# A change to a kernel

A Trainium2 kernel in Tile for eight cores. Each change is traced through the code before it is run; then its result is given, and at the end why.

## The inputs

From the reference program:

~~~python
kernel_name = 'mk_macaron_d2_jaxref_r8_f95d7f'
~~~

The reference program's inputs, by name, type and shape, before any split over the cores:

~~~text
L0_attn_x: bfloat16 [32, 256, 128]
L0_attn_Wq: bfloat16 [128, 128]
L0_attn_bq: bfloat16 [128]
L0_attn_Wd: bfloat16 [128, 32]
L0_attn_bd: bfloat16 [32]
L0_attn_Wu: bfloat16 [32, 256]
L0_attn_bu: bfloat16 [256]
L0_attn_Wo: bfloat16 [128, 128]
L0_attn_bo: bfloat16 [128]
L0_ffn_weight: bfloat16 [128, 128]
L0_ffn_aux_weight1: bfloat16 [128, 128]
L0_ffn_aux_weight2: bfloat16 [128, 128]
L0_ffn_bias: bfloat16 [128]
L1_attn_Q: bfloat16 [64, 128, 16]
L1_attn_K: bfloat16 [64, 128, 16]
L1_attn_V: bfloat16 [64, 128, 16]
L1_attn_W: bfloat16 [128, 64, 16]
L1_ffn_w_freq_real: bfloat16 [128, 128]
L1_ffn_w_freq_imag: bfloat16 [128, 128]
L1_ffn_bias: bfloat16 [128]
~~~

## The kernel

This version passes the check below. Lines that stand in the diff are not repeated here, as marked.

~~~python
import numpy as np
import concourse.bass as bass
from concourse import mybir
AF = mybir.ActivationFunctionType
OP = mybir.AluOpType
BF = mybir.dt.bfloat16
# ... lines 7 to 13 stand in the diff
def _consts():
    import ml_dtypes
    bf = ml_dtypes.bfloat16
    n = np.arange(128)
# ... lines 18 to 27 stand in the diff
def kernel(tc, ins, outs):
    nc = tc.nc
# ... lines 30 to 77 stand in the diff
        nc.sync.dma_start(out=qk[64:128, :], in_=ins["L1_attn_K"][:, :, :].rearrange("q d h -> q (d h)"))
        v2 = wp.tile([128, 2048], BF, name="v2")
        vflat = ins["L1_attn_V"][:, :, :].rearrange("q d h -> q (d h)")
        nc.sync.dma_start(out=v2[0:64, :], in_=vflat)
# ... lines 82 to 114 stand in the diff
            k.wkv = sb("wkv", [128, 2, 16, 8])
            k.bkv = sb("bkv", [128, 2, 16, 8])
            nc.vector.tensor_copy(k.wkv[:], p2[:, 0:256].rearrange("p (h two e) -> p two h e", two=2, e=8))
            nc.vector.tensor_tensor(
                k.bkv[:].rearrange("p two h e -> p h two e"),
                p2[:, 256:512].rearrange("p (h two e) -> p h two e", two=2, e=8),
# ... lines 121 to 132 stand in the diff
            nc.tensor.matmul(p[:, 0:256], lhsT=wi[:], rhs=sc, start=False, stop=True)
            ab = sb("ab", [128, 256])
            nc.scalar.copy(ab[:], p[:, 0:256])
            p2 = mmtile("p_m")
            nc.tensor.matmul(p2[:, 0:128], lhsT=ab[:, 0:128], rhs=C, start=True, stop=False)
            nc.tensor.matmul(p2[:, 0:128], lhsT=ab[:, 128:256], rhs=S, start=False, stop=True)
            k.m1 = sb("m1", [128, 128])
            nc.vector.tensor_scalar(k.m1[:], p2[:, 0:128], 1.0 / 128.0, None, op0=OP.mult)
# ... lines 141 to 152 stand in the diff
                for i in range(8):
# ... lines 154 to 315 stand in the diff
                        nc.tensor.matmul(
                            p[:], lhsT=xT[:, t * 128 : (t + 1) * 128], rhs=k.wvT[:, jj * 512 : (jj + 1) * 512],
                            start=True, stop=True,
                        )
# ... lines 320 to 352 stand in the diff
                        r = slice(64 * a, 64 * a + 64)
                        o = pS[:, a, 0:256] if kt == 0 else pS[:, a, 256:384]
                        nc.tensor.matmul(
                            o, lhsT=kT[r, j, kt * 128 : (kt + 1) * 128], rhs=qT[r, j, kt * 128 : 256],
                            start=True, stop=True,
                        )
                pt = ptp.tile([128, 2, 384], BF, name="pt")
                nc.scalar.activation(pt[:], pS[:, :, 0:384], AF.Exp, scale=1.0 / 128.0)
                dv = pt[:].rearrange("p a (g e) -> p a g e", e=128)[:, :, 0:3:2, :]
                nc.gpsimd.affine_select(
# ... lines 363 to 384 stand in the diff
                    n = 128 * (t + 1)
                    p = mmtile("p_s")
                    nc.tensor.matmul(
                        p[:, 0:n], lhsT=qT[r, j, t * 128 : (t + 1) * 128], rhs=kT[r, j, 0:n], start=True, stop=True
                    )
                    sm = wk.tile([128, 256], F32, name="sm")
                    nc.vector.tensor_tensor(sm[:, 0:n], p[:, 0:n], causal[:, 256 - n : 256], op=OP.add)
                    mx = wk.tile([128, 1], F32, name="mx")
# ... lines 393 to 399 stand in the diff
                    nc.vector.reciprocal(rz[:], z[:])
                    pT = mmtile("p_eT", (128, 256), BF)
                    for c in range(t + 1):
                        nc.tensor.transpose(pT[:, c * 128 : (c + 1) * 128], e[:, c * 128 : (c + 1) * 128], ident)
                    eT = wk.tile([128, 256], BF, name="eT")
                    nc.vector.tensor_copy(eT[:, 0:n], pT[:, 0:n])
                    py = mmtile("py_s", tag="y")
                    for c in range(t + 1):
                        nc.tensor.matmul(
                            py[:, 0:64], lhsT=eT[:, c * 128 : (c + 1) * 128], rhs=va[:, c, h, 0:64],
# ... lines 410 to 460 stand in the diff
~~~

## The check

Each version is built for the chip and then run in the instruction-level simulator with its race detector on. The run must end, and the outputs must be finite and agree with the reference within bounds. A version can fail by a data race, a semaphore race, a deadlock, NaN or inf, wrong values, a read of memory that it has not written, or a refusal by the build. The simulator fills memory that was never written with NaN and refuses most reads of bytes that still belong to an earlier tile. Tile gives a tile its slot at its first write; tiles of one tag take their slots in the order in which the code first writes them, while other ready work may be reordered; a deadlock over slots is found when the kernel is built.

## Change 1, to the kernel above

~~~diff
--- before.py
+++ after.py
@@ -7,7 +7,7 @@
 F32 = mybir.dt.float32
 I32 = mybir.dt.int32
 PSUM = bass.MemoryType.PSUM
-NB, H = 4, 16
+NB, H, GB = 4, 16, 2
 GROUPS = [list(range(8))]
 def input_shard_spec():
     return {"L0_attn_x": (("core_a", "core_b", "hbm"), None, None)}
@@ -18,10 +18,11 @@
     ang = 2.0 * np.pi * ((n[:, None] * n[None, :]) % 128) / 128.0
     c, s = np.cos(ang), np.sin(ang)
     ident = np.eye(128)
+    center = ident - 1.0 / 128.0
     onesk = np.full((128, 128), 1.0 / 128.0)
+    cc, scn = c @ center, s @ center
     blk = (n[:, None] // 8 == n[None, :] // 8).astype(np.float64)
-    blk16 = (n[:, None] // 8 == np.arange(16)[None, :]).astype(np.float64)
-    arr = np.concatenate([ident, onesk, c, s, s, -c, blk, blk16], axis=1)
+    arr = np.concatenate([ident, center, onesk, 0.5 * ident, blk, c, s, cc, scn, scn, -cc], axis=1)
     return arr.astype(np.float32).astype(bf)
 class K:
     pass
@@ -30,48 +31,46 @@
     k = K()
     out = outs[0]
     cdram = nc.inline_tensor(_consts(), name="consts")
+    nc.scalar.preload_act_table_set("natural_log_exp_and_others")
     with (
         tc.tile_pool(name="w", bufs=1) as wp,
         tc.tile_pool(name="act", bufs=4) as ap_,
-        tc.tile_pool(name="wk", bufs=4) as wk,
+        tc.tile_pool(name="wk", bufs=2) as wk,
         tc.tile_pool(name="pt", bufs=6) as ptp,
         tc.tile_pool(name="ps", bufs=2, space=PSUM) as ps,
     ):
-        xin = ins["L0_attn_x"][:, :, :].rearrange("b (t p) d -> p b t d", p=128)
-        x0 = []
-        for b in range(NB):
-            t = wp.tile([128, 2, 128], BF, name=f"x0_{b}")
-            (nc.sync if b % 2 == 0 else nc.scalar).dma_start(out=t[:], in_=xin[:, b])
-            x0.append(t)
-        cst = wp.tile([128, 6 * 128 + 128 + 16], BF, name="cst")
-        nc.sync.dma_start(out=cst[:], in_=cdram[:, :])
-        ident = cst[:, 0:128]
-        onesk = cst[:, 128:256]
-        cs = cst[:, 256:512]
-        sc = cst[:, 512:768]
-        C, S = cst[:, 256:384], cst[:, 384:512]
-        blk = cst[:, 768:896]
-        blk16 = cst[:, 896:912]
+        xin = ins["L0_attn_x"][:, :, :].rearrange("b (t p) d -> p (b t) d", p=128)
+        x0 = wp.tile([128, 2 * NB, 128], BF, name="x0")
+        nc.sync.dma_start(out=x0[:, 0:4], in_=xin[:, 0:4])
+        cst = wp.tile([128, 11 * 128], BF, name="cst")
+        nc.scalar.dma_start(out=cst[:, 0:640], in_=cdram[:, 0:640])
+        nc.sync.dma_start(out=x0[:, 4:8], in_=xin[:, 4:8])
+        ident, center, onesk, half_i, blk, C, S = (cst[:, i * 128 : (i + 1) * 128] for i in range(7))
+        cs, sc = cst[:, 896:1152], cst[:, 1152:1408]
         def load(name, shape, src, eng):
             t = wp.tile(shape, BF, name=name)
             eng.dma_start(out=t[:], in_=src)
             return t
+        def col(name, n, eng):
+            return load(name + "_c", [n, 1], ins[name][:].unsqueeze(1), eng)
         def bcast(name, n, eng):
             return load(name + "_b", [128, n], ins[name][:].unsqueeze(0).to_broadcast([128, n]), eng)
         w1 = load("w1", [128, 128], ins["L0_ffn_weight"][:, :], nc.scalar)
         w2 = load("w2", [128, 128], ins["L0_ffn_aux_weight1"][:, :], nc.scalar)
         w3 = load("w3", [128, 128], ins["L0_ffn_aux_weight2"][:, :], nc.sync)
-        b_f = bcast("L0_ffn_bias", 128, nc.gpsimd)
+        bf_c = col("L0_ffn_bias", 128, nc.gpsimd)
         wq = load("wq", [128, 128], ins["L0_attn_Wq"][:, :], nc.sync)
-        wd = load("wd", [128, 32], ins["L0_attn_Wd"][:, :], nc.sync)
+        wd = load("wd", [128, 32], ins["L0_attn_Wd"][:, :], nc.scalar)
         wu = load("wu", [32, 256], ins["L0_attn_Wu"][:, :], nc.sync)
-        bq16 = load("bq16", [128, 1], ins["L0_attn_bq"][:].unsqueeze(1), nc.gpsimd)
-        bd16 = load("bd16", [32, 1], ins["L0_attn_bd"][:].unsqueeze(1), nc.gpsimd)
+        bq_c = col("L0_attn_bq", 128, nc.gpsimd)
+        bd_c = col("L0_attn_bd", 32, nc.gpsimd)
         bu = bcast("L0_attn_bu", 256, nc.gpsimd)
         wo = load("wo", [128, 128], ins["L0_attn_Wo"][:, :], nc.sync)
-        bo = bcast("L0_attn_bo", 128, nc.gpsimd)
-        wr = load("wr", [128, 128], ins["L1_ffn_w_freq_real"][:, :], nc.gpsimd)
-        wi = load("wi", [128, 128], ins["L1_ffn_w_freq_imag"][:, :], nc.gpsimd)
+        bo_c = col("L0_attn_bo", 128, nc.gpsimd)
+        nc.scalar.dma_start(out=cst[:, 640:1408], in_=cdram[:, 640:1408])
+        wr = load("wr", [128, 128], ins["L1_ffn_w_freq_real"][:, :], nc.sync)
+        wi = load("wi", [128, 128], ins["L1_ffn_w_freq_imag"][:, :], nc.sync)
+        b1_c = col("L1_ffn_bias", 128, nc.gpsimd)
         b_1 = bcast("L1_ffn_bias", 128, nc.gpsimd)
         qk = wp.tile([128, 2048], BF, name="qk")
         nc.sync.dma_start(out=qk[0:64, :], in_=ins["L1_attn_Q"][:, :, :].rearrange("q d h -> q (d h)"))
@@ -82,33 +81,39 @@
         nc.sync.dma_start(out=v2[64:128, 0:2047], in_=vflat[:, 1:2048])
         nc.gpsimd.memset(v2[64:128, 2047:2048], 0.0)
         wt = load("wt", [128, 1024], ins["L1_attn_W"][:, :, :].rearrange("d v h -> d (v h)"), nc.sync)
-        mh = wp.tile([128, 8], F32, name="mh")
-        nc.gpsimd.memset(mh[:], -0.5)
         def mmtile(name, shape=(128, 512), dt=F32, tag="mm"):
             return ps.tile(list(shape), dt, name=name, tag=tag)
         def sb(name, shape, dt=BF):
             return wp.tile(shape, dt, name=name)
+        def f32col(name, src, mul=1.0):
+            t = sb(name, [128, 1], F32)
+            nc.gpsimd.tensor_scalar(t[:], src[:], mul, None, op0=OP.mult)
+            return t
         def prep_ffn():
-            p = mmtile("p_t", (128, 256), BF)
-            nc.tensor.transpose(p[:, 0:128], w2[:], ident)
-            nc.tensor.transpose(p[:, 128:256], w1[:], ident)
-            wT = sb("w12T", [128, 256])
-            nc.vector.tensor_copy(wT[:], p[:])
+            p = mmtile("p_t", (128, 128), BF)
+            nc.tensor.transpose(p[:], w2[:], ident)
+            w2T = sb("w2T", [128, 128])
+            nc.vector.tensor_copy(w2T[:], p[:])
+            pc = mmtile("p_w1T")
+            nc.tensor.matmul(pc[:, 0:128], lhsT=w1[:], rhs=center, start=True, stop=True)
+            w1T = sb("w1T", [128, 128])
+            nc.scalar.copy(w1T[:], pc[:, 0:128])
             p2 = mmtile("p_w23")
-            nc.tensor.matmul(p2[:, 0:128], lhsT=wT[:, 0:128], rhs=w3[:], start=True, stop=True)
+            nc.tensor.matmul(p2[:, 0:128], lhsT=w2T[:], rhs=w3[:], start=True, stop=True)
             w23 = sb("w23", [128, 128])
             nc.vector.tensor_copy(w23[:], p2[:, 0:128])
             p3 = mmtile("p_w123")
-            nc.tensor.matmul(p3[:, 0:128], lhsT=wT[:, 128:256], rhs=w23[:], start=True, stop=True)
+            nc.tensor.matmul(p3[:, 0:128], lhsT=w1T[:], rhs=w23[:], start=True, stop=True)
             k.wf = sb("wf", [128, 128])
             nc.vector.tensor_copy(k.wf[:], p3[:, 0:128])
+            k.nbf = f32col("nbf", bf_c, -2.0)
         def prep_attn0():
-            p = mmtile("p_wdT", (32, 128), BF)
-            nc.tensor.transpose(p[:], wd[:], ident)
+            p = mmtile("p_wdT")
+            nc.tensor.matmul(p[0:32, 0:128], lhsT=wd[:], rhs=center, start=True, stop=True)
             wdT = sb("wdT", [32, 128])
-            nc.vector.tensor_copy(wdT[:], p[:])
+            nc.vector.tensor_copy(wdT[:], p[0:32, 0:128])
             bdb = sb("bdb", [32, 128])
-            nc.vector.tensor_copy(bdb[:], bd16[:].to_broadcast([32, 128]))
+            nc.vector.tensor_copy(bdb[:], bd_c[:].to_broadcast([32, 128]))
             p2 = mmtile("p_wdu")
             nc.tensor.matmul(p2[:, 0:256], lhsT=wdT[:], rhs=wu[:], start=True, stop=True)
             nc.tensor.matmul(p2[:, 256:512], lhsT=bdb[:], rhs=wu[:], start=True, stop=True)
@@ -121,12 +126,14 @@
                 bu[:].rearrange("p (h two e) -> p h two e", two=2, e=8),
                 op=OP.add,
             )
+            p3 = mmtile("p_wq")
+            nc.tensor.matmul(p3[:, 0:128], lhsT=center, rhs=wq[:], start=True, stop=True)
+            k.wqc = sb("wqc", [128, 128])
+            nc.scalar.copy(k.wqc[:], p3[:, 0:128])
             k.wo2 = sb("wo2", [128, 128])
             nc.gpsimd.tensor_scalar(k.wo2[:], wo[:], 2.0, None, op0=OP.mult)
-            k.bo2 = sb("bo2", [128, 128])
-            nc.gpsimd.tensor_scalar(k.bo2[:], bo[:], 2.0, None, op0=OP.mult)
-            k.bq = sb("bq", [128, 1], F32)
-            nc.gpsimd.tensor_copy(k.bq[:], bq16[:])
+            k.bo2 = f32col("bo2", bo_c, 2.0)
+            k.bq = f32col("bq", bq_c)
         def prep_fft():
             p = mmtile("p_ab")
             nc.tensor.matmul(p[:, 0:256], lhsT=wr[:], rhs=cs, start=True, stop=False)
@@ -141,12 +148,15 @@
             k.m2 = sb("m2", [128, 128])
             nc.gpsimd.tensor_scalar(k.m2[:], k.m1[:], 0.5, None, op0=OP.mult)
             k.b2 = sb("b2", [128, 128])
-            nc.gpsimd.tensor_scalar(k.b2[:], b_1[:], 0.5, None, op0=OP.mult)
+            nc.gpsimd.tensor_scalar(k.b2[:], b_1[:], 0.5, -1.0, op0=OP.mult, op1=OP.add)
+            k.b1 = f32col("b1", b1_c)
         def prep_attn1():
             k.wqT = sb("wqT", [128, 16, 64])
             k.wkT = sb("wkT", [128, 16, 64])
             k.wvT = sb("wvT", [128, 1024])
             k.wp = sb("wpT", [128, 8, 128])
+            wt2 = sb("wt2", [128, 16, 64])
+            nc.gpsimd.tensor_copy(wt2[:], wt[:].rearrange("p (v h) -> p h v", h=16))
             qkv = qk[:].rearrange("p (d h) -> p d h", h=16)
             for g in range(2):
                 p = mmtile(f"p_qk{g}", (128, 1024), BF)
@@ -154,162 +164,175 @@
                     nc.tensor.transpose(p[:, i * 128 : (i + 1) * 128], qkv[:, :, g * 8 + i], ident)
                 pv = p[:].rearrange("p (i two e) -> p two i e", i=8, two=2)
                 nc.vector.tensor_copy(k.wqT[:, g * 8 : g * 8 + 8, :], pv[:, 0])
-                nc.scalar.copy(k.wkT[:, g * 8 : g * 8 + 8, :], pv[:, 1])
+                nc.vector.tensor_copy(k.wkT[:, g * 8 : g * 8 + 8, :], pv[:, 1])
+                yield
             v2v = v2[:].rearrange("p (d h) -> p d h", h=16)
             p = mmtile("p_v", (128, 1024), BF)
             for j in range(8):
                 nc.tensor.transpose(p[:, j * 128 : (j + 1) * 128], v2v[:, :, 2 * j], ident)
             nc.vector.tensor_copy(k.wvT[:], p[:])
-            wt2 = sb("wt2", [128, 16, 64])
-            nc.gpsimd.tensor_copy(wt2[:], wt[:].rearrange("p (v h) -> p h v", h=16))
+            yield
             p = mmtile("p_w", (128, 1024), BF)
             for j in range(8):
-                nc.tensor.transpose(p[:, j * 128 : (j + 1) * 128], wt2[:, 2 * j : 2 * j + 2, :].rearrange("p a e -> p (a e)"), ident)
+                nc.tensor.transpose(
+                    p[:, j * 128 : (j + 1) * 128], wt2[:, 2 * j : 2 * j + 2, :].rearrange("p a e -> p (a e)"), ident
+                )
             nc.vector.tensor_scalar(
                 k.wp[:], p[:].rearrange("p (j d) -> p j d", j=8), 0.125, None, op0=OP.mult
             )
-        def layernorm_T(xt, eps):
-            st = wk.tile([128, 2, 6], F32, name="st")
-            mv = wk.tile([128, 2, 2], F32, name="mv")
-            for t in range(2):
-                nc.vector.bn_stats(st[:, t], xt[:, t])
-            for t in range(2):
-                nc.vector.bn_aggr(mv[:, t], st[:, t])
-            ve = wk.tile([128, 2], F32, name="ve")
-            nc.gpsimd.tensor_scalar(ve[:], mv[:, :, 1], eps, None, op0=OP.add)
-            rs = wk.tile([128, 2], F32, name="rs")
-            nc.gpsimd.tensor_tensor(rs[:], ve[:], mh[:, 0:2], op=OP.pow)
-            xn = wk.tile([128, 2, 128], BF, name="xn")
-            for t in range(2):
-                nc.gpsimd.tensor_scalar(
-                    xn[:, t], xt[:, t], mv[:, t, 0:1], rs[:, t : t + 1], op0=OP.subtract, op1=OP.mult
-                )
-            pT = mmtile("pT", (128, 256), BF)
-            for t in range(2):
-                nc.tensor.transpose(pT[:, t * 128 : (t + 1) * 128], xn[:, t], ident)
-            xT = wk.tile([128, 256], BF, name="xT")
-            nc.vector.tensor_copy(xT[:], pT[:])
-            return xT
-        def linear(xT, w, bias):
-            p = mmtile("p_lin")
-            for t in range(2):
-                o = p[:, t * 128 : (t + 1) * 128]
-                nc.tensor.matmul(o, lhsT=onesk, rhs=bias, start=True, stop=False)
-                nc.tensor.matmul(o, lhsT=xT[:, t * 128 : (t + 1) * 128], rhs=w, start=False, stop=True)
-            return p[:, 0:256].rearrange("p (t d) -> p t d", t=2)
-        def newx():
-            return ap_.tile([128, 2, 128], BF, name="X", bufs=NB * 6)
-        def ffn0(xt, first):
-            xT = layernorm_T(xt, 1e-5 if first else 4e-5)
-            p = linear(xT, k.wf[:], b_f[:])
-            th = wk.tile([128, 2, 128], BF, name="th")
-            nc.scalar.activation(th[:], p, AF.Tanh)
+            yield
+        n = 256 * GB
+        def newx(nm="X"):
+            return ap_.tile([128, n], BF, name=nm, bufs=16 // GB)
+        def norm(X, n=n, exact=False, wide=False):
+            if wide:
+                pw = ps.tile([128, 2, 512], F32, name="pw", tag="S")
+                pc, pv = pw[:, 0, 0:n], pw[:, 1, 0:n]
+            else:
+                pc, pv = mmtile("p_xc", (128, n))[:], mmtile("p_var", (128, n))[:]
+            nc.tensor.matmul(pc, lhsT=center, rhs=X, start=True, stop=True)
+            sq = wk.tile([128, n], BF, name="sq")
+            nc.scalar.activation(sq[:], pc, AF.Square)
+            if exact:
+                xc = wk.tile([128, n], BF, name="xc")
+                nc.vector.tensor_copy(xc[:], pc)
+                X = xc[:]
+            nc.tensor.matmul(pv, lhsT=onesk, rhs=sq[:], start=True, stop=True)
+            ln = wk.tile([128, n], F32, name="ln")
+            nc.scalar.activation(ln[:], pv, AF.Ln, bias=k.eps[:])
+            rs = wk.tile([128, n], BF, name="rs")
+            nc.scalar.activation(rs[:], ln[:], AF.Exp, scale=-0.5)
+            xn = ap_.tile([128, n], BF, name="xn3") if exact else wk.tile([128, n], BF, name="xn")
+            nc.vector.tensor_tensor(xn[:], X, rs[:], op=OP.mult)
+            return xn
+        def ffn0(X, w):
+            xn = norm(X[:], wide=w)
+            yield
+            p = mmtile("p_f", (128, n), tag="y" if w else "mm")
+            nc.tensor.matmul(p[:], lhsT=k.wf[:], rhs=xn[:], start=True, stop=True)
+            e = wk.tile([128, n], F32, name="e")
+            nc.scalar.activation(e[:], p[:], AF.Exp, scale=-2.0, bias=k.nbf[:])
+            em = wk.tile([128, n], F32, name="em")
+            nc.vector.tensor_scalar(em[:], e[:], 1e19, None, op0=OP.min)
+            l = wk.tile([128, n], F32, name="l")
+            nc.scalar.activation(l[:], em[:], AF.Ln, bias=1.0)
+            s = wk.tile([128, n], F32, name="s")
+            nc.scalar.activation(s[:], l[:], AF.Exp, scale=-1.0)
             xo = newx()
-            if first:
-                nc.vector.scalar_tensor_tensor(xo[:], xt[:], 2.0, th[:], op0=OP.mult, op1=OP.add)
-            else:
-                nc.vector.tensor_tensor(xo[:], xt[:], th[:], op=OP.add)
+            nc.vector.scalar_tensor_tensor(xo[:], s[:], 2.0, X[:], op0=OP.mult, op1=OP.add)
+            yield
             return xo
-        def ffn1(xt):
-            xT = layernorm_T(xt, 4e-5)
-            p = linear(xT, k.m1[:], b_1[:])
+        def ffn1(X, w):
+            xn = norm(X[:], wide=w)
+            yield
+            p = mmtile("p_f", (128, n), tag="y" if w else "mm")
+            nc.tensor.matmul(p[:], lhsT=k.m1[:], rhs=xn[:], start=True, stop=True)
+            xo = newx("X3")
+            nc.vector.scalar_tensor_tensor(xo[:], p[:], k.b1[:], X[:], op0=OP.add, op1=OP.add)
+            yield
+            return xo
+        def attn0(X, w):
+            xn = norm(X[:], wide=w)
+            yield
+            pq = mmtile("pq", (128, n), tag="y" if w else "mm")
+            nc.tensor.matmul(pq[:], lhsT=k.wqc[:], rhs=xn[:], start=True, stop=True)
+            qm = wk.tile([128, n], F32, name="qm")
+            nc.vector.tensor_scalar(qm[:], pq[:], k.bq[:], 0.0, op0=OP.add, op1=OP.min)
+            qr = wk.tile([128, n], BF, name="qr")
+            nc.scalar.activation(qr[:], pq[:], AF.Relu, bias=k.bq[:])
+            qe = wk.tile([128, n], BF, name="qe")
+            nc.scalar.activation(qe[:], qm[:], AF.Exp)
+            qf = wk.tile([128, n], BF, name="qf")
+            nc.vector.tensor_tensor(qf[:], qe[:], qr[:], op=OP.add)
+            yield
+            at = wk.tile([128, n], BF, name="at")
+            for g in range(GB):
+                c0 = g * 256
+                pk = mmtile("pk")
+                pkv = pk[:].rearrange("p (t two e) -> p t two e", t=2, two=2)
+                for t in range(2):
+                    o = pk[:, t * 256 : (t + 1) * 256]
+                    nc.tensor.matmul(o, lhsT=onesk, rhs=k.bkv[:].rearrange("p a h e -> p (a h e)"), start=True, stop=False)
+                    nc.tensor.matmul(
+                        o, lhsT=xn[:, c0 + t * 128 : c0 + (t + 1) * 128],
+                        rhs=k.wkv[:].rearrange("p a h e -> p (a h e)"), start=False, stop=True,
+                    )
+                km = wk.tile([128, 2, 128], F32, name="km")
+                nc.vector.tensor_scalar(km[:], pkv[:, :, 0, :], 0.0, None, op0=OP.min)
+                kr = wk.tile([128, 2, 128], BF, name="kr")
+                nc.scalar.activation(kr[:], pkv[:, :, 0, :], AF.Relu)
+                va = wk.tile([128, 2, 129], BF, name="va")
+                nc.gpsimd.memset(va[:, :, 128:129], 1.0)
+                nc.scalar.copy(va[:, :, 0:128], pkv[:, :, 1, :])
+                ke = wk.tile([128, 2, 128], BF, name="ke")
+                nc.scalar.activation(ke[:], km[:], AF.Exp)
+                kf = wk.tile([128, 2, 128], BF, name="kf")
+                nc.vector.tensor_tensor(kf[:], ke[:], kr[:], op=OP.add)
+                pc = mmtile("pc")
+                for t in range(2):
+                    nc.tensor.matmul(pc[:, 0:129], lhsT=kf[:, t], rhs=va[:, t], start=(t == 0), stop=(t == 1))
+                ctx = wk.tile([128, 2, 128], BF, name="ctx")
+                nc.vector.tensor_tensor(ctx[:, 0], pc[:, 0:128], blk, op=OP.mult)
+                nc.vector.tensor_scalar(ctx[:, 1], blk, pc[:, 128:129], None, op0=OP.mult)
+                po = mmtile("po", tag="y" if w else "mm")
+                for t in range(2):
+                    nc.tensor.matmul(
+                        po[:, t * 256 : (t + 1) * 256], lhsT=ctx[:, t], rhs=qf[:, c0 : c0 + 256], start=True, stop=True
+                    )
+                ld = wk.tile([128, 256], F32, name="ld")
+                nc.scalar.activation(ld[:], po[:, 256:512], AF.Ln, bias=k.e6[:])
+                rd = wk.tile([128, 256], F32, name="rd")
+                nc.scalar.activation(rd[:], ld[:], AF.Exp, scale=-1.0)
+                nc.vector.tensor_tensor(at[:, c0 : c0 + 256], po[:, 0:256], rd[:], op=OP.mult)
+                yield
+            p = mmtile("p_o", (128, n))
+            nc.tensor.matmul(p[:], lhsT=k.wo2[:], rhs=at[:], start=True, stop=True)
             xo = newx()
-            nc.vector.tensor_tensor(xo[:], p, xt[:], op=OP.add)
+            nc.vector.scalar_tensor_tensor(xo[:], p[:], k.bo2[:], X[:], op0=OP.add, op1=OP.add)
+            yield
             return xo
-        def ffn1_out(xt):
-            xT = layernorm_T(xt, 4e-5)
-            p = linear(xT, k.m2[:], k.b2[:])
-            o = wk.tile([128, 2, 128], BF, name="o")
-            nc.vector.scalar_tensor_tensor(o[:], xt[:], 0.5, p, op0=OP.mult, op1=OP.add)
-            return o
-        def attn0(xt):
-            xT = layernorm_T(xt, 4e-5)
-            pq = mmtile("pq", tag="y")
-            nc.tensor.matmul(pq[:, 0:256], lhsT=wq[:], rhs=xT[:], start=True, stop=True)
-            qm = wk.tile([128, 256], F32, name="qm")
-            nc.vector.tensor_scalar(qm[:], pq[:, 0:256], k.bq[:], 0.0, op0=OP.add, op1=OP.min)
-            qr = wk.tile([128, 256], BF, name="qr")
-            nc.scalar.activation(qr[:], pq[:, 0:256], AF.Relu, bias=k.bq[:])
-            qe = wk.tile([128, 256], BF, name="qe")
-            nc.scalar.activation(qe[:], qm[:], AF.Exp)
-            qf = wk.tile([128, 256], BF, name="qf")
-            nc.vector.tensor_tensor(qf[:], qe[:], qr[:], op=OP.add)
-            pk = mmtile("pk")
-            pkv = pk[:].rearrange("p (t two e) -> p t two e", t=2, two=2)
-            for t in range(2):
-                o = pk[:, t * 256 : (t + 1) * 256]
-                nc.tensor.matmul(o, lhsT=onesk, rhs=k.bkv[:].rearrange("p a h e -> p (a h e)"), start=True, stop=False)
-                nc.tensor.matmul(
-                    o, lhsT=xT[:, t * 128 : (t + 1) * 128], rhs=k.wkv[:].rearrange("p a h e -> p (a h e)"),
-                    start=False, stop=True,
-                )
-            km = wk.tile([128, 2, 128], F32, name="km")
-            nc.vector.tensor_scalar(km[:], pkv[:, :, 0, :], 0.0, None, op0=OP.min)
-            kr = wk.tile([128, 2, 128], BF, name="kr")
-            nc.scalar.activation(kr[:], pkv[:, :, 0, :], AF.Relu)
-            va = wk.tile([128, 2, 129], BF, name="va")
-            nc.gpsimd.memset(va[:, :, 128:129], 1.0)
-            nc.scalar.copy(va[:, :, 0:128], pkv[:, :, 1, :])
-            ke = wk.tile([128, 2, 128], BF, name="ke")
-            nc.scalar.activation(ke[:], km[:], AF.Exp)
-            kf = wk.tile([128, 2, 128], BF, name="kf")
-            nc.vector.tensor_tensor(kf[:], ke[:], kr[:], op=OP.add)
-            pc = mmtile("pc")
-            for t in range(2):
-                nc.tensor.matmul(pc[:, 0:129], lhsT=kf[:, t], rhs=va[:, t], start=(t == 0), stop=(t == 1))
-            ctx = wk.tile([128, 144], BF, name="ctx")
-            nc.vector.tensor_tensor(ctx[:, 0:128], pc[:, 0:128], blk, op=OP.mult)
-            nc.vector.tensor_tensor(ctx[:, 128:144], pc[:, 128:129].to_broadcast([128, 16]), blk16, op=OP.mult)
-            po = mmtile("po", tag="y")
-            for t in range(2):
-                nc.tensor.matmul(
-                    po[:, t * 144 : (t + 1) * 144], lhsT=qf[:, t * 128 : (t + 1) * 128], rhs=ctx[:], start=True, stop=True
-                )
-            pov = po[:, 0:288].rearrange("p (t e) -> p t e", t=2)
-            dn = wk.tile([128, 2, 16], F32, name="dn")
-            nc.vector.tensor_scalar(dn[:], pov[:, :, 128:144], 1e-6, None, op0=OP.add)
-            rz = wk.tile([128, 2, 16], F32, name="rz0")
-            nc.vector.reciprocal(rz[:], dn[:])
-            at = wk.tile([128, 2, 128], BF, name="at")
-            for t in range(2):
-                nc.vector.tensor_tensor(
-                    at[:, t].rearrange("p (h e) -> p h e", h=16),
-                    pov[:, t, 0:128].rearrange("p (h e) -> p h e", h=16),
-                    rz[:, t].unsqueeze(2).to_broadcast([128, 16, 8]),
-                    op=OP.mult,
-                )
-            pT = mmtile("pT", (128, 256), BF)
-            for t in range(2):
-                nc.tensor.transpose(pT[:, t * 128 : (t + 1) * 128], at[:, t], ident)
-            aT = wk.tile([128, 256], BF, name="aT")
-            nc.vector.tensor_copy(aT[:], pT[:])
-            p = linear(aT, k.wo2[:], k.bo2[:])
-            xo = newx()
-            nc.vector.tensor_tensor(xo[:], p, xt[:], op=OP.add)
-            return xo
-        rzall = wp.tile([128, NB, 8, 4], F32, name="rzall")
-        def proj(xt):
-            xT = layernorm_T(xt, 4e-5)
+        def pre(g, w):
+            pT = mmtile("pT0", (128, n), BF)
+            for i in range(2 * GB):
+                nc.tensor.transpose(pT[:, i * 128 : (i + 1) * 128], x0[:, g * 2 * GB + i], ident)
+            X = newx()
+            nc.vector.tensor_scalar(X[:], pT[:], 2.0, None, op0=OP.mult)
+            yield
+            X = yield from ffn0(X, w)
+            X = yield from attn0(X, w)
+            X = yield from ffn0(X, w)
+            X = yield from ffn1(X, w)
+            k.X3[g] = X
+            k.xn3[g] = norm(X[:], exact=True, wide=w)
+            yield
+        okc = wp.tile([128, NB], F32, name="okc")
+        k.X3, k.xn3 = {}, {}
+        def cols(d, b):
+            return d[b // GB][:, (b % GB) * 256 : (b % GB) * 256 + 256]
+        def proj(b):
+            xT = cols(k.xn3, b)
             qT = ap_.tile([128, 8, 256], BF, name="qT", bufs=2)
             kT = ap_.tile([128, 8, 256], BF, name="kT", bufs=2)
             va = ap_.tile([128, 2, 16, 65], BF, name="vaug", bufs=2)
+            k.qkv[b] = (qT, kT, va)
             nc.gpsimd.memset(va[:, :, :, 64:65], 1.0)
             for jj in range(4):
-                for w, dst, eng in ((k.wqT, qT, 0), (k.wkT, kT, 1)):
+                for w, dst in ((k.wqT, qT), (k.wkT, kT)):
                     p = mmtile("p_qkp")
                     for i in range(2):
                         j = jj * 2 + i
                         nc.tensor.matmul(
                             p[:, i * 256 : (i + 1) * 256],
                             lhsT=w[:, 2 * j : 2 * j + 2, :].rearrange("p a e -> p (a e)"),
-                            rhs=xT[:], start=True, stop=True,
+                            rhs=xT, start=True, stop=True,
                         )
                     o = dst[:, jj * 2 : jj * 2 + 2, :]
                     pi = p[:].rearrange("p (i n) -> p i n", i=2)
-                    if eng == 0:
+                    if w is k.wkT and jj % 2 == 0:
+                        nc.scalar.copy(o, pi)
+                    else:
                         nc.vector.tensor_copy(o, pi)
-                    else:
-                        nc.scalar.copy(o, pi)
+                    yield
                 if jj < 2:
                     for t in range(2):
                         p = mmtile("p_vp")
@@ -320,33 +343,32 @@
                         nc.vector.tensor_copy(
                             va[:, t, jj * 8 : jj * 8 + 8, 0:64], p[:].rearrange("p (h e) -> p h e", h=8)
                         )
-            return qT, kT, va
-        def zproj(xt, yn):
+                        yield
+        def yT_part(yT, yn, jj):
+            pT = mmtile("p_yT", (128, 2, 256), BF)
+            for i in range(2):
+                for t in range(2):
+                    j = jj * 2 + i
+                    nc.tensor.transpose(
+                        pT[:, i, t * 128 : (t + 1) * 128],
+                        yn[:, t, 2 * j : 2 * j + 2, :].rearrange("p a e -> p (a e)"), ident,
+                    )
+            nc.vector.tensor_copy(yT[:, jj * 2 : jj * 2 + 2, :], pT[:])
+        def zproj(b, yT):
+            p = mmtile("p_z")
+            for j in range(8):
+                nc.tensor.matmul(
+                    p[:, 0:256], lhsT=k.wp[:, j, :], rhs=yT[:, j, :], start=(j == 0), stop=(j == 7)
+                )
+            xo = ap_.tile([128, 256], BF, name="X4", bufs=4)
+            nc.vector.tensor_tensor(xo[:], p[:, 0:256], cols(k.X3, b), op=OP.add)
+            return xo
+        def attn1(b):
+            qT, kT, va = k.qkv[b]
+            yn = ap_.tile([128, 2, 16, 64], BF, name="yn", bufs=2)
             yT = ap_.tile([128, 8, 256], BF, name="yT", bufs=2)
-            for jj in range(4):
-                pT = mmtile("p_yT", (128, 2, 256), BF)
-                for i in range(2):
-                    for t in range(2):
-                        j = jj * 2 + i
-                        nc.tensor.transpose(
-                            pT[:, i, t * 128 : (t + 1) * 128],
-                            yn[:, t, 2 * j : 2 * j + 2, :].rearrange("p a e -> p (a e)"), ident,
-                        )
-                nc.vector.tensor_copy(yT[:, jj * 2 : jj * 2 + 2, :], pT[:])
-            p = mmtile("p_z")
-            for t in range(2):
-                for j in range(8):
-                    nc.tensor.matmul(
-                        p[:, t * 128 : (t + 1) * 128], lhsT=yT[:, j, t * 128 : (t + 1) * 128], rhs=k.wp[:, j, :],
-                        start=(j == 0), stop=(j == 7),
-                    )
-            xo = newx()
-            nc.vector.tensor_tensor(xo[:], p[:, 0:256].rearrange("p (t d) -> p t d", t=2), xt[:], op=OP.add)
-            return xo
-        def attn1(b, xt):
-            qT, kT, va = proj(xt)
-            yn = ap_.tile([128, 2, 16, 64], BF, name="yn", bufs=2)
-            for j in range(8):
+            rzb = ap_.tile([128, 8, 2, 2], F32, name="rzb", bufs=2)
+            def scores(j):
                 pS = ps.tile([128, 2, 512], F32, name="pS", tag="S")
                 for kt in range(2):
                     for a in range(2):
@@ -363,22 +385,42 @@
                     dv, dv, pattern=[[0, 2], [0, 2], [1, 128]], compare_op=OP.is_ge, fill=0.0, base=0,
                     channel_multiplier=-1,
                 )
+                return pt
+            def values(j, pt):
                 py = ps.tile([128, 2, 2, 65], F32, name="py", tag="y")
                 for a in range(2):
                     h = 2 * j + a
                     nc.tensor.matmul(py[:, 0, a, :], lhsT=pt[:, a, 0:128], rhs=va[:, 0, h, :], start=True, stop=True)
                     nc.tensor.matmul(py[:, 1, a, :], lhsT=pt[:, a, 128:256], rhs=va[:, 0, h, :], start=True, stop=False)
                     nc.tensor.matmul(py[:, 1, a, :], lhsT=pt[:, a, 256:384], rhs=va[:, 1, h, :], start=False, stop=True)
-                rz = rzall[:, b, j].rearrange("p (t a) -> p t a", t=2)
-                nc.vector.reciprocal(rz, py[:, :, :, 64])
+                nc.vector.reciprocal(rzb[:, j], py[:, :, :, 64])
                 nc.vector.tensor_tensor(
                     yn[:, :, 2 * j : 2 * j + 2, :], py[:, :, :, 0:64],
-                    rz.unsqueeze(3).to_broadcast([128, 2, 2, 64]), op=OP.mult,
+                    rzb[:, j].unsqueeze(3).to_broadcast([128, 2, 2, 64]), op=OP.mult,
                 )
-            return zproj(xt, yn)
-        def attn1_truemax(xt):
-            qT, kT, va = proj(xt)
+            pts = {}
+            LAG = 2
+            for j in range(8 + LAG):
+                if j < 8:
+                    pts[j] = scores(j)
+                if j >= LAG:
+                    values(j - LAG, pts.pop(j - LAG))
+                    if (j - LAG) % 2 == 1:
+                        yT_part(yT, yn, (j - LAG) // 2)
+                yield
+            rzf = rzb[:].rearrange("p j t a -> p (j t a)")
+            le = wk.tile([128, 32], F32, name="le")
+            nc.vector.tensor_scalar(le[:], rzf, 1e30, None, op0=OP.is_le)
+            le2 = wk.tile([128, 32], F32, name="le2")
+            nc.vector.scalar_tensor_tensor(
+                le2[:], rzf, 1e-30, le[:], op0=OP.is_ge, op1=OP.mult, accum_out=okc[:, b : b + 1]
+            )
+            k.x4[b] = zproj(b, yT)
+            yield
+        def attn1_truemax(b):
+            qT, kT, va = k.qkv[b]
             yn = ap_.tile([128, 2, 16, 64], BF, name="yn", bufs=2)
+            yT = ap_.tile([128, 8, 256], BF, name="yT", bufs=2)
             for h in range(H):
                 j, r = h // 2, slice(64 * (h % 2), 64 * (h % 2) + 64)
                 for t in range(2):
@@ -393,7 +435,7 @@
                     nc.vector.reduce_max(mx[:], sm[:, 0:n], axis=mybir.AxisListType.X)
                     nm = wk.tile([128, 1], F32, name="nm")
                     nc.vector.tensor_scalar(nm[:], mx[:], -1.0 / 128.0, None, op0=OP.mult)
-                    e = wk.tile([128, 256], BF, name="e")
+                    e = wk.tile([128, 256], BF, name="es")
                     z = wk.tile([128, 1], F32, name="z")
                     nc.scalar.activation(e[:, 0:n], sm[:, 0:n], AF.Exp, scale=1.0 / 128.0, bias=nm[:], accum_out=z[:])
                     rz = wk.tile([128, 1], F32, name="rzs")
@@ -410,51 +452,92 @@
                             start=(c == 0), stop=(c == t),
                         )
                     nc.vector.tensor_scalar(yn[:, t, h, :], py[:, 0:64], rz[:], None, op0=OP.mult)
-            return zproj(xt, yn)
+            for jj in range(4):
+                yT_part(yT, yn, jj)
+            k.x4[b] = zproj(b, yT)
+        ov = out[:, :, :].rearrange("(r b) (p t) d -> b p r (t d)", b=NB, t=2)
+        evs = [wp.tile([128, 8, 258], BF, name=f"ev{b}") for b in range(NB)]
+        def tail(b):
+            x4 = k.x4[b]
+            xn = norm(x4[:], n=256)
+            yield
+            p = mmtile("p_out")
+            xnv = xn[:].rearrange("p (c t) -> p t c", t=2)
+            x4v = x4[:].rearrange("p (c t) -> p t c", t=2)
+            for t in range(2):
+                o = p[:, t * 128 : (t + 1) * 128]
+                nc.tensor.matmul(o, lhsT=onesk, rhs=k.b2[:], start=True, stop=False)
+                nc.tensor.matmul(o, lhsT=x4v[:, t], rhs=half_i, start=False, stop=False)
+                nc.tensor.matmul(o, lhsT=xnv[:, t], rhs=k.m2[:], start=False, stop=True)
+            ob = wk.tile([128, 258], BF, name="ob")
+            nc.vector.tensor_copy(ob[:, 0:256], p[:, 0:256])
+            nc.vector.tensor_copy(ob[:, 256:258].bitcast(F32), okc[:, b : b + 1])
+            yield
+            ev = evs[b]
+            with tc.collective(replica_groups=GROUPS, shared_outs=[ev[:]], sems=1) as cc:
+                (recv,) = cc.sems
+                inc = cc.remote_dma_broadcast_einops(
+                    ev[:], ob[:], remote_sem=recv, repeat="R p f -> S p R f"
+                )
+                cc.wait_inc(recv, inc, acquire=[ev[:]])
+            nc.sync.dma_start(out=ov[b][:, 0:4], in_=ev[:, 0:4, 0:256])
+            nc.scalar.dma_start(out=ov[b][:, 4:8], in_=ev[:, 4:8, 0:256])
+            yield
+        k.qkv, k.x4 = {}, {}
+        k.eps = sb("eps", [128, 1], F32)
+        nc.gpsimd.memset(k.eps[:], 4e-5)
+        k.e6 = sb("e6", [128, 1], F32)
+        nc.gpsimd.memset(k.e6[:], 1e-6)
+        def run(*gens):
+            gens = list(gens)
+            while gens:
+                gens = [g for g in gens if next(g, 1) is None]
+        def weave(main, *others):
+            rest = [g for g in others]
+            for _ in main:
+                for _ in range(2):
+                    while rest and next(rest[0], 1) is not None:
+                        rest.pop(0)
+            for g in rest:
+                for _ in g:
+                    pass
         prep_ffn()
-        X = [ffn0(x0[b], True) for b in range(NB)]
         prep_attn0()
-        X = [attn0(X[b]) for b in range(NB)]
         prep_fft()
-        X = [ffn0(X[b], False) for b in range(NB)]
-        prep_attn1()
-        X3 = [ffn1(X[b]) for b in range(NB)]
-        x4 = wp.tile([128, NB, 2, 128], BF, name="x4")
+        for _ in prep_attn1():
+            pass
+        def chain(*gens):
+            for g in gens:
+                yield from g
+        run(pre(0, True))
+        run(proj(0))
+        weave(attn1(0), pre(1, False), proj(1))
+        for b in range(1, NB):
+            others = [tail(b - 1)]
+            if b + 1 < NB:
+                others.append(proj(b + 1))
+            weave(attn1(b), *others)
+        run(tail(NB - 1))
+        okall = wp.tile([128, NB * 8], F32, name="okall")
         for b in range(NB):
-            xo = attn1(b, X3[b])
-            nc.gpsimd.tensor_copy(x4[:, b], xo[:])
-        causal = wp.tile([128, 256], F32, name="causal")
-        nc.gpsimd.memset(causal[:], 0.0)
-        nc.gpsimd.affine_select(
-            causal[:, 128:256], causal[:, 128:256], pattern=[[-1, 128]], compare_op=OP.is_ge, fill=-1e30, base=0,
-            channel_multiplier=1,
-        )
-        rzf = rzall[:].rearrange("p b j e -> p (b j e)")
-        le = wp.tile([128, 128], F32, name="le")
-        nc.vector.tensor_scalar(le[:], rzf, 1e30, None, op0=OP.is_le)
-        okc = wp.tile([128, 1], F32, name="okc")
-        nc.vector.scalar_tensor_tensor(le[:], rzf, 1e-30, le[:], op0=OP.is_ge, op1=OP.mult, accum_out=okc[:])
+            nc.vector.tensor_copy(okall[:, b * 8 : b * 8 + 8].unsqueeze(2), evs[b][:, :, 256:258].bitcast(F32))
+        oks = wp.tile([128, 1], F32, name="oks")
+        nc.vector.reduce_sum(oks[:], okall[:], axis=mybir.AxisListType.X)
         ones = wp.tile([128, 128], F32, name="ones")
         nc.gpsimd.memset(ones[:], 1.0)
         pf = mmtile("pf")
-        nc.tensor.matmul(pf[:, 0:1], lhsT=ones[:], rhs=okc[:], start=True, stop=True)
+        nc.tensor.matmul(pf[:, 0:1], lhsT=ones[:], rhs=oks[:], start=True, stop=True)
         flag = wp.tile([128, 1], I32, name="flag")
-        nc.vector.tensor_scalar(flag[:], pf[:, 0:1], 128.0 * 128.0 - 0.5, None, op0=OP.is_lt)
+        nc.vector.tensor_scalar(flag[:], pf[:, 0:1], 128.0 * 128.0 * 8.0 - 0.5, None, op0=OP.is_lt)
         fv = nc.values_load(flag[0:1, 0:1], min_val=0, max_val=1)
-        with tc.If(fv > 0):
+        with tc.If(fv > 0, preferred_fallthrough_block=False):
+            causal = wp.tile([128, 256], F32, name="causal")
+            nc.gpsimd.memset(causal[:], 0.0)
+            nc.gpsimd.affine_select(
+                causal[:, 128:256], causal[:, 128:256], pattern=[[-1, 128]], compare_op=OP.is_ge, fill=-1e30, base=0,
+                channel_multiplier=1,
+            )
             for b in range(NB):
-                xo = attn1_truemax(X3[b])
-                nc.gpsimd.tensor_copy(x4[:, b], xo[:])
-        ov = out[:, :, :].rearrange("(r b) (t p) d -> b p r t d", b=NB, p=128)
-        for b in range(NB):
-            o = ffn1_out(x4[:, b])
-            ev = ap_.tile([128, 8, 256], BF, name="ev", bufs=4)
-            with tc.collective(replica_groups=GROUPS, shared_outs=[ev[:]], sems=1) as cc:
-                (recv,) = cc.sems
-                inc = cc.remote_dma_broadcast_einops(
-                    ev[:], o[:].rearrange("p t d -> p (t d)"), remote_sem=recv, repeat="R p f -> S p R f"
-                )
-                cc.wait_inc(recv, inc, acquire=[ev[:]])
-            e4 = ev[:].rearrange("p r (t d) -> p r t d", t=2)
-            nc.sync.dma_start(out=ov[b][:, :, 0], in_=e4[:, :, 0])
-            nc.scalar.dma_start(out=ov[b][:, :, 1], in_=e4[:, :, 1])
+                run(proj(b))
+                attn1_truemax(b)
+                run(tail(b))
~~~

### Trace

1. Hunks in order.
 - `GB = 2`; the constants become eleven 128-column blocks.
 - Activation preload; `wk` falls from 4 to 2 buffers.
 - `x0` becomes one tile with two loads; `cst` loads in two parts; biases become columns.
 - `mh` goes, `f32col` comes; the prep functions fold centering into the weights.
 - `prep_attn1` becomes a generator and `wt2` moves earlier.
 - Layers 0 and 1 are rewritten feature-major with `norm`, `ffn0`, `ffn1`, `attn0`, `pre`. `proj`, `zproj` and `attn1` become generators or pieces of them.
 - A new `tail` holds output and collective, with `evs`, `ob`, `okc`.
 - The driver uses `run` and `weave`; the fallback `If` moves to the end and contains `tail`.

2. Constants: do the slices match? The concatenation is ident 0, center 128, onesk 256, half 384, blk 512, c 640, s 768, cc 896, scn 1024, scn 1152, -cc 1280, ending at 1408 = 11·128. The seven-way unpack gives `C` = 640:768 and `S` = 768:896. `cs` = 896:1152 is [cc, scn] and `sc` = 1152:1408 is [scn, -cc]. The DMAs cover 0:640 and 640:1408, so every column has a writer.

3. Is the mean removed wherever `xn` is `X * rs` uncentered?
 - `w1T` is w1ᵀ·center, so `wf` = center·w1·w23.
 - `wdT` is wdᵀ·center on `p[0:32, 0:128]`, so `wkv` is centered; `wqc` is center·wq.
 - In `prep_fft`, `ab` has columns from c@center and s@center, and those become the rows of `m1`; `m2` is half of it.
 - `proj` feeds raw attention weights, and there `exact=True` copies the centered `pc` into `xc`.
 All five consumers are covered.

4. `ffn0` no longer uses Tanh: does a constant go missing? exp(-2p-2b), then Ln(e+1), then Exp(-l) gives sigmoid(2z); `s*2 + X` is X + tanh + 1. Two calls leave +2 in the residual. The norms remove it by centering. `tail` multiplies by `half_i`, giving +1, and `b2` is 0.5·bias − 1. The offset closes. The old first call scaled x by 2 with eps 1e-5 on x; now `pre` doubles first and eps is 4e-5, which is equivalent. `em` caps at 1e19 before Ln, so no infinity reaches `l`.

5. `attn0` transposed. `po[:, 0:256]` = ctx0ᵀ·qf, indexed [v, token]. `ctx[:, 1]` = blk times the per-partition k sum, so columns 256:512 hold each head's denominator repeated on its eight v rows. Ln with `k.e6` and Exp(-1) form the reciprocal, as the old add of 1e-6 did. `blk` is symmetric. `at` is already feature-major, so `wo2` as lhsT contracts correctly and `bo2` is a partition column. The one PSUM tensor per Vector instruction is respected; `pc[:, 128:129]` is a pointer scalar beside SBUF `blk`.

6. PSUM space. `mm` is 2 slots of one bank, `y` 2 of one, `S` 2 of two: 8 banks. `mmtile("p_f", (128, 512))` F32 is 2048 bytes, exactly a bank; `pw` fits `S`.

7. Accumulation groups. In `tail`, per t: `onesk` with start, `half_i`, then `m2` with stop. The second group's start clears bits in the same bank, but the first group is complete by then, and the Trainium skill's PSUM page says the clear touches bits, not data. The same holds for `pk` and `po`.

8. Can slots deadlock? Any tile held across a `yield` matters.
 - PSUM: `pc`/`pv` in `norm`, `p_f`, `pq`, `pk`, `pc`, `po`, `p_out` and `p_yT` are each written and fully read before the next `yield`. In the non-wide path `norm` needs two `mm` slots with Square between; both are free once earlier readers finish.
 - `pt`: iteration j writes pts[j] and retires j−2, so three live against six slots.
 - `X`: four per `pre`, two groups, 8 buffers. `X3` 2 of 8, `xn3` 2 of 4.
 - `wk` with 2: `xn` and `qf` live through `attn0`, yet the generator woven beside it is `attn1(0)`, which allocates only `le` and `le2`. `km` to `rd` are consumed inside each g trip.
 - `qT`/`kT`/`vaug` with 2: `proj(b+1)` takes the slot of b−1, whose `attn1` was fully emitted earlier. `yn`, `yT`, `rzb` likewise.
 No later-emitted instruction is needed to free a slot.

9. Driver trips. `run` keeps a generator while `next` gives None. `weave(attn1(0), pre(1), proj(1))`: two steps of the others per main step, the rest drained after. So `k.xn3[1]` exists before `proj(2)` at b=1. At b=1 `tail(0)` then `proj(2)` run; `k.x4[0]` exists. At b=3 only `tail(2)` is woven, then `run(tail(3))`. `k.qkv` and `k.x4` are assigned before the first generator step.

10. Output index. `ov` uses token = 2p+t; `xnv` and `x4v` split columns as (c t), so output partition c at t is token 2c+t. `ev[:, 0:4, 0:256]` matches `ov[b][:, 0:4]`, [128, 4, 256].

11. The flag. `ob[:, 256:258].bitcast(F32)` starts at byte 512, and `ev` rows are 516 bytes, so each start is a multiple of four. Per b, 32 entries count; 32·4·8·128 = 131072 = 128·128·8. Each `okc` column is written in `attn1(b)` before `tail(b)`. All cores sum the same 8 columns per b, so they branch alike, and the collective inside the `If` would be entered by all or none. The reads of `evs` follow `acquire=[ev[:]]`.

12. Does the collective in the `If` break anything? The outcome counts lie inside the threshold, so the branch is not taken. `causal` is assigned there before `attn1_truemax` uses it. The Trainium skill does not say how a builder treats such a block; nothing printed shows a refusal.

13. Space: roughly 57 KiB in `wk`, 63 in `act`, 52 in `w`, 9 in `pt`, about 181 of 208 KiB. Not near the limit.

14. Precision: `rs` in bf16 costs about 0.2 percent per token, and `b2` near −1 rounds by at most about 0.004. Both are of bf16 output size.

15. No step produced a fault. The riskiest new access is the count riding in `ev` columns 256:258, closed by `cc.wait_inc(recv, inc, acquire=[ev[:]])`. Residual doubt lies in the collective inside `tc.If` and in tolerance. The forecast is a pass.

Verdict before the run: it passes the check (chance of passing: 80 in 100).

### Result

The version passed the check.

## Why change 1 passed

A near version deadlocked:

~~~text
concourse.bass_interp.DeadlockException: Deadlock detected!
Tile xn_1126 (needed by I-1127, InstTensorTensor from kernel.py::203) is waiting for a slot of tag 'xn' (without tag= or offset=, a tile's tag is its name) of pool 'wk' (bufs=4); all of that tag's slots are held by xn_787, xn_801, xn_815, xn_829.
Tile p_yT_1441 (needed by I-1442, InstMatmult from kernel.py::349) is waiting for a slot of tag 'mm' of pool 'ps' (bufs=2); all of that tag's slots are held by p_out_1136, p_out_1391.
If the tiles on a line above must be live at the same time, raise bufs= for their tag or give some of them another tag.
[cut]
~~~

From that version to this one (the hunks that bear on the fault; 7 others are left out):

~~~diff
--- before.py
+++ after.py
@@ -8,5 +8,5 @@
 I32 = mybir.dt.int32
 PSUM = bass.MemoryType.PSUM
-NB, H, GB = 4, 16, 1
+NB, H, GB = 4, 16, 2
 GROUPS = [list(range(8))]
 def input_shard_spec():
@@ -36,5 +36,5 @@
         tc.tile_pool(name="w", bufs=1) as wp,
         tc.tile_pool(name="act", bufs=4) as ap_,
-        tc.tile_pool(name="wk", bufs=4) as wk,
+        tc.tile_pool(name="wk", bufs=2) as wk,
         tc.tile_pool(name="pt", bufs=6) as ptp,
         tc.tile_pool(name="ps", bufs=2, space=PSUM) as ps,
@@ -184,27 +184,30 @@
         n = 256 * GB
         def newx(nm="X"):
-            return ap_.tile([128, n], BF, name=nm, bufs=24 // GB)
-        def norm(X, n=n, exact=False):
-            pc = mmtile("p_xc", (128, n))
-            nc.tensor.matmul(pc[:], lhsT=center, rhs=X, start=True, stop=True)
+            return ap_.tile([128, n], BF, name=nm, bufs=16 // GB)
+        def norm(X, n=n, exact=False, wide=False):
+            if wide:
+                pw = ps.tile([128, 2, 512], F32, name="pw", tag="S")
+                pc, pv = pw[:, 0, 0:n], pw[:, 1, 0:n]
+            else:
+                pc, pv = mmtile("p_xc", (128, n))[:], mmtile("p_var", (128, n))[:]
+            nc.tensor.matmul(pc, lhsT=center, rhs=X, start=True, stop=True)
             sq = wk.tile([128, n], BF, name="sq")
-            nc.scalar.activation(sq[:], pc[:], AF.Square)
+            nc.scalar.activation(sq[:], pc, AF.Square)
             if exact:
                 xc = wk.tile([128, n], BF, name="xc")
-                nc.vector.tensor_copy(xc[:], pc[:])
+                nc.vector.tensor_copy(xc[:], pc)
                 X = xc[:]
-            pv = mmtile("p_var", (128, n))
-            nc.tensor.matmul(pv[:], lhsT=onesk, rhs=sq[:], start=True, stop=True)
+            nc.tensor.matmul(pv, lhsT=onesk, rhs=sq[:], start=True, stop=True)
             ln = wk.tile([128, n], F32, name="ln")
-            nc.scalar.activation(ln[:], pv[:], AF.Ln, bias=k.eps[:])
+            nc.scalar.activation(ln[:], pv, AF.Ln, bias=k.eps[:])
             rs = wk.tile([128, n], BF, name="rs")
             nc.scalar.activation(rs[:], ln[:], AF.Exp, scale=-0.5)
-            xn = wk.tile([128, n], BF, name="xn")
+            xn = ap_.tile([128, n], BF, name="xn3") if exact else wk.tile([128, n], BF, name="xn")
             nc.vector.tensor_tensor(xn[:], X, rs[:], op=OP.mult)
             return xn
-        def ffn0(X):
-            xn = norm(X[:])
-            yield
-            p = mmtile("p_f", (128, n))
+        def ffn0(X, w):
+            xn = norm(X[:], wide=w)
+            yield
+            p = mmtile("p_f", (128, n), tag="y" if w else "mm")
             nc.tensor.matmul(p[:], lhsT=k.wf[:], rhs=xn[:], start=True, stop=True)
             e = wk.tile([128, n], F32, name="e")
~~~

The likeliest break is the lifetime of `k.xn3`. `pre` stores `k.xn3[g] = norm(X[:], exact=True, wide=w)`, and `proj(b)` reads it twice: in the main flow and again in the fallback's `run(proj(b))`, emitted after every woven `tail`. These tiles therefore stay live until the end.

The line that keeps this right is `ap_.tile([128, n], BF, name="xn3") if exact else wk.tile([128, n], BF, name="xn")`: two tiles against the four slots of `act`, under their own tag.

In the near version `exact` tiles came from `wk` under tag `xn`. With `GB` 1, four groups filled its four slots: `xn_787, xn_801, xn_815, xn_829`. Their numbers are 14 apart, which is the seven tiles and seven instructions of one `exact` call of `norm`; a plain call has six of each. The first `tail`'s `xn_1126` could never get one. Each `p_out` takes its `mm` slot with the `onesk` matmul, which needs no `xn`, then stalls on `xnv`. `p_out_1136` and `p_out_1391`, likely from two tails, fill `mm`, so `p_yT_1441` waits too.

The new `GB` and `bufs` alone would leave two held tiles in two slots, the same cycle (not run). The deciding rule is from the code and the message: a slot is freed only after its tile's last emitted reader, and the fallback counts although its branch may not be taken.

On a chip. No chip run of this version is shown, and a pass in the simulator leaves that open.

The trace in hindsight. Step 8 decided it with "`xn3` 2 of 4", which is correct. It did not say why the separate tag matters: the fallback's `run(proj(b))` reads those tiles again, after all woven tails. Step 15 named the flag columns of `ev` as riskiest, while the near version's failure lay in this tag. No step that bears on the result is false; step 1's "biases become columns" is too broad, since `bu` and `b_1` stay broadcast rows. Recounted: PSUM 8 banks, threshold 131072, `X` 8 of 8, about 181 KiB or slightly less. Step 12's "so the branch is not taken" rests on a guess about the inputs. The pass settles for the checker the doubts on the collective inside `tc.If` and on tolerance.

To carry over. When a rewrite stores a helper's result for later readers, find the last emitted reader, fallback branches included, and count all stored tiles plus the next short-lived one against the slots of their tag.
